# Multi-head cross-attention, masked experts and a routed mixture of experts

A Trainium2 kernel in raw Bass, and a series of changes to it. Each change is traced through the code, then its result is given.

The kernel runs three stages with hand-placed semaphores on the five engines: `attention`, `project_and_experts` and `mixture`. In `attention`, PE interleaves, over the steps of a head before the last, score blocks into `Sb`, halves of score pairs of later heads into `Mb`, and the weighted sums into `Ob`. DVE reduces the pairs to row maxima and splits them into three bfloat16 parts in `m3`, which PE transposes and ACT copies into extra rows of the query stack, and ACT takes the exponentials into four `weights` slots. `project_and_experts` applies the output projection, a norm, four masked experts and a second norm, with PSUM `banks` shared among PE, ACT and DVE. `mixture` routes each token to six of 64 experts, gathers rows by indirect DMA, and adds results back, with the shared expert computed alongside the routing.

## The inputs

The reference program's inputs, by name, type and shape:

~~~text
x: float32 [4, 256, 256]
itok_BxS_13_99985: int32 [4, 256]
ctx_2048: float32 [4, 256, 256]
L0_attn_kv_k: float32 [32, 128, 256]
L0_attn_kv_v: float32 [32, 128, 256]
L0_attn_Wq: float32 [256, 256]
L0_attn_Wo: float32 [256, 256]
L0_ffn_gate_w: float32 [64, 256]
L0_ffn_w_gate_up: float32 [64, 352, 256]
L0_ffn_w_down: float32 [64, 256, 176]
L0_ffn_ws_gate_up: float32 [704, 256]
L0_ffn_ws_down: float32 [256, 352]
~~~

## The kernel

This version passes the check below. Parts that the changes do not touch are left out, as marked.

~~~python
import numpy as np
import concourse.bass as bass
from concourse import mybir
from contextlib import ExitStack
F32 = mybir.dt.float32
BF16 = mybir.dt.bfloat16
I32 = mybir.dt.int32
U32 = mybir.dt.uint32
ALU = mybir.AluOpType
ACT = mybir.ActivationFunctionType
AX = mybir.AxisListType
P = 128
T, D = 1024, 256
DC = D // P
QT = T // P
HEADS, HD = 16, 16
KV = 4096
KT = KV // P
SCALE = 1.0 / 4.0
EPS = 1e-5
GROUPS = [(0, 0), (0, 1), (0, 2), (1, 0), (1, 1), (2, 0)]
RUNS = [(0, 3), (1, 2), (2, 1)]
ROWS = len(GROUPS) * HD
MROWS = 3
RING = 4
AHEAD = 3
HALF = 512
PAIRS = QT * KV // 1024
FIRST_PAIRS = 6
STEPS = 2 * KT
ROWS_AT = (STEPS - 4, STEPS - 1)
STARTED = 3
SLOTS = 4
SG = STEPS // 4
CHS = [1024, 512]
E1 = 4
F1 = 256
VOCAB = 12500
def attention(nc, ctx, a, oT, keep):
    sb = lambda name, shape, dt: ctx.enter_context(nc.sbuf_tensor(name, shape, dt))
    pb = lambda name, shape: ctx.enter_context(nc.psum_tensor(name, shape, F32))
    sem = lambda name: ctx.enter_context(nc.semaphore(name))
    flat = oT[:, :, :].rearrange("p h t -> p (h t)")
# ... lines 44 to 75 left out
    m3 = sb("m3", [P, QT, 3], BF16)
    ident = sb("ident_bf", [P, P], BF16)
    zero = sb("zero", [P, KT * HD], F32)
    Mb = pb("Mb", [P, 2, 1024])
# ... lines 80 to 82 left out
    kparts = nc.dram_tensor("kparts", [3, D, KV], BF16, kind="Internal").ap()
    qparts = nc.dram_tensor("qparts", [3, D, T], BF16, kind="Internal").ap()
# ... lines 85 to 113 left out
    LOADED = 2 * len(RUNS) * 16
    NCHS = [KV // ch for ch in CHS]
    UNITS = [("k", 0), ("k", 1), ("q", 0), ("q", 1)] + [("k", i) for i in range(2, NCHS[0])] + [("q", 2), ("q", 3)]
# ... lines 117 to 121 left out
    TURNS = [(0, 0)] + [turn for u in range(len(UNITS)) for turn in ((u + 1, 0), (u, 1)) if turn[0] < len(UNITS)]
    nth_turn = {turn: n + 1 for n, turn in enumerate(TURNS)}
    RING_OF = [(kind, k) for n in range(STEPS)
# ... lines 125 to 127 left out
    LAST_BANKS = [Sb[:, n, :] for n in range(3)] + [Mb[:, n // 2, n % 2 * HALF:(n % 2 + 1) * HALF] for n in range(4)]
# ... lines 129 to 138 left out
    def _(sp):
# ... lines 140 to 211 left out
        def head(h, b, stack, v):
# ... lines 213 to 215 left out
            if stack:
                sp.wait_ge(s_st, h * STEPS)
                load_stack(h + AHEAD, (b + AHEAD) % RING)
        sp.wait_ge(s_qw, 4 * 16)
# ... lines 220 to 298 left out
    def _(act):
        for u, second in TURNS:
            (kind, i), (src, res, part) = UNITS[u], unit(u)
            if second:
                act.wait_ge(s_rl, nth_turn[u, 0])
                nc.scalar.activation(part[1], res[:, :], ACT.Copy).then_inc(s_hm, 1)
            else:
                if kind == "q":
                    act.wait_ge(s_q, i + 1)
                else:
                    act.wait_ge(s_ksrc[0][i], 16)
                    if i >= 3:
                        act.wait_ge(s_kw[0][i - 3], 16)
                nc.scalar.activation(part[0], src[:, :], ACT.Copy).then_inc(s_hm, 1)
        def move_rows(h, b, half):
            act.wait_ge(s_mt, 2 * h + half + 1)
            nc.scalar.activation(qstack[b][ROWS:ROWS + MROWS, half * HALF:(half + 1) * HALF],
                                 Sb[ROWS:ROWS + MROWS, bank("row", half), :], ACT.Copy).then_inc(s_qm, 1)
        def exps(h, first, end, last=False):
            for n in range(first, end):
                g = n // 4
                act.wait_ge(s_st, STEPS * h + n + 1)
                if n % 4 == 0:
                    act.wait_ge(s_pv, SLOTS + SG * h + g - (SLOTS - 1))
                nc.scalar.activation(weights[:, g % SLOTS, n % 4, :], block_bank(n, last), ACT.Exp, scale=SCALE
                                     ).then_inc(s_exp, 1)
        def move_sums(h, half):
            act.wait_ge(s_pv, SLOTS + SG * h + (half + 1) * SG // 2)
            nc.scalar.activation(oT[:, bass.ds(h, 1), half * HALF:(half + 1) * HALF].rearrange("p o n -> p (o n)"),
                                 Ob[:, :], ACT.Copy).then_inc(s_ot, 1)
        def head(h, b, last):
            exps(h, STARTED, KT + STARTED, last)
            move_sums(h, 0)
            exps(h, KT + STARTED, ROWS_AT[0], last)
            if not last:
                move_rows(h + 1, (b + 1) % RING, 0)
            exps(h, ROWS_AT[0], ROWS_AT[1], last)
            if not last:
                move_rows(h + 1, (b + 1) % RING, 1)
            exps(h, ROWS_AT[1], STEPS, last)
            if not last:
                exps(h + 1, 0, STARTED)
            move_sums(h, 1)
        for half in range(2):
            move_rows(0, 0, half)
        exps(0, 0, STARTED)
        with act.Fori(0, HEADS // RING - 1) as i:
            for b in range(RING):
                head(RING * i + b, b, False)
        for h in range(HEADS - RING, HEADS):
            head(h, h % RING, h == HEADS - 1)
    @block.vector
    def _(dve):
        nc.vector.memset(zero[:, :], 0.0).then_inc(s_zero, 1)
        for u, second in TURNS:
            src, res, part = unit(u)
            if second:
                dve.wait_ge(s_hm, nth_turn[u, 1])
                dve.wait_ge(s_rl, nth_turn[u, 0])
                nc.vector.tensor_tensor(part[2], res[:, :], part[1], ALU.subtract).then_inc(s_rl, 1)
            else:
                dve.wait_ge(s_hm, nth_turn[u, 0])
                if u >= 2:
                    dve.wait_ge(s_rl, nth_turn[u - 2, 1])
                nc.vector.tensor_tensor(res[:, :], src[:, :], part[0], ALU.subtract).then_inc(s_rl, 1)
        def link(ins, count):
            ins.then_inc(s_mch, 1)
            dve.wait_ge(s_mch, count)
        CHAIN = 3
        def high_part(h, first):
            if not first:
                dve.wait_ge(s_mt, 2 * h)
            dve.wait_ge(s_mred, PAIRS * (h + 1))
            link(nc.vector.tensor_reduce(mres[:, :], mx4[:, :, :], AX.X, ALU.max), CHAIN * h + 1)
            nc.vector.tensor_copy(m3[:, :, 0], mres[:, :]).then_inc(s_mch, 1)
        def middle_part(h):
            dve.wait_ge(s_mch, CHAIN * h + 2)
            link(nc.vector.tensor_tensor(mres2[:, :], mres[:, :], m3[:, :, 0], ALU.subtract), CHAIN * h + 3)
            nc.vector.tensor_copy(m3[:, :, 1], mres2[:, :]).then_inc(s_mid, 1)
        def low_part(h):
            dve.wait_ge(s_mid, h + 1)
            nc.vector.tensor_tensor(m3[:, :, 2], mres2[:, :], m3[:, :, 1], ALU.subtract).then_inc(s_m3, 1)
        def maxima(h, first, chain):
            for j in range(PAIRS):
                qt, kc = (j % QT, j // QT) if first else (j // 4, j % 4)
                dve.wait_ge(s_mx, PAIRS * h + j + 1)
                nc.vector.tensor_reduce(mx4[:, qt, kc:kc + 1], Mb[:, j % 2, :], AX.X, ALU.max).then_inc(s_mred, 1)
                if chain and j == 0:
                    middle_part(h - 1)
                if chain and j == 1:
                    low_part(h - 1)
            high_part(h, first)
        maxima(0, True, False)
        middle_part(0)
        low_part(0)
        maxima(1, False, False)
        with dve.Fori(0, HEADS // RING - 1) as i:
            for b in range(RING):
                maxima(RING * i + b + 2, False, True)
        for h in range(HEADS - RING + 2, HEADS):
            maxima(h, False, True)
        middle_part(HEADS - 1)
        low_part(HEADS - 1)
    @block.tensor
    def _(pe):
        pe.wait_ge(s_x, 32)
        for n in range(4):
            c, half = n // 2, n % 2
            for k in range(DC):
                last = nc.tensor.matmul(Qb[n], wqT[:, k, c * P:(c + 1) * P],
                                        xT[:, k, half * HALF:(half + 1) * HALF], start=(k == 0), stop=(k == DC - 1))
            last.then_inc(s_q, 1)
        def pair(h, b, j, u, first):
            if u == 0 and not (first and j < 2):
                pe.wait_ge(s_mred, PAIRS * h + j - 1)
            qt, kc = (j % QT, j // QT) if first else (j // 4, j % 4)
            if first and u == 0 and qt == 0:
                pe.wait_ge(s_first[kc], len(RUNS) * 16)
            k0 = kc * 1024 + u * HALF
            last = nc.tensor.matmul(Mb[:, j % 2, u * HALF:(u + 1) * HALF], qstack[b][0:ROWS, qt * P:(qt + 1) * P],
                                    kstack[b][0:ROWS, k0:k0 + HALF], start=True, stop=True)
            if u == 1:
                last.then_inc(s_mx, 1)
        def max_rows(h, half):
            for qt in range(4):
                last = nc.tensor.matmul(Sb[ROWS:ROWS + MROWS, bank("row", half), qt * P:(qt + 1) * P], m3[:, 4 * half + qt, :],
                                        ident[:, :], start=True, stop=True)
            last.then_inc(s_mt, 1)
        def weigh(h, b, g):
            half, s = g // (SG // 2), g % (SG // 2)
            if s == 0:
                if g == 0:
                    pe.wait_ge(s_v, h + 1)
                pe.wait_ge(s_ot, 2 * h + half + 1)
            pe.wait_ge(s_exp, STEPS * h + 4 * g + 4)
            for c in range(4):
                last = nc.tensor.matmul(Ob[32 * c:32 * c + 32, :], vpad[b % 2][:, 4 * s + c, :],
                                        weights[:, g % SLOTS, c, :], start=(s == 0), stop=(s == SG // 2 - 1),
                                        skip_group_check=True)
            last.then_inc(s_pv, 1)
        def steps(h, b, nth, left, first, end):
            for n in range(first, end):
                half, kt = n // KT, n % KT
                if n in ROWS_AT and left >= 1:
                    if n == ROWS_AT[0]:
                        pe.wait_ge(s_m3, h + 2)
                    part = ROWS_AT.index(n)
                    pe.wait_ge(*bank_free(h, "row", part))
                    max_rows(h + 1, part)
                if n % KT == 0:
                    pe.wait_ge(s_qm, 2 * h + half + 1)
                if left < 1 and n >= 3:
                    if n >= len(LAST_BANKS):
                        pe.wait_ge(s_exp, STEPS * h + n - len(LAST_BANKS) + 1)
                elif not (isinstance(h, int) and h == 0 and n < 3):
                    pe.wait_ge(*bank_free(h, "block", n))
                elif n == 1:
                    pe.wait_ge(s_qm, 2)
                nc.tensor.matmul(block_bank(n, left < 1), kstack[b][:, kt * P:(kt + 1) * P],
                                 qstack[b][:, half * HALF:(half + 1) * HALF], start=True, stop=True
                                 ).then_inc(s_st, 1)
                j = n // 2 + FIRST_PAIRS
                if j < PAIRS and left >= 1:
                    pair(h + 1, (b + 1) % RING, j, n % 2, False)
                elif left >= 2:
                    if j == PAIRS and n % 2 == 0:
                        stacked(b + 2, nth)
                    pair(h + 2, (b + 2) % RING, j - PAIRS, n % 2, False)
                if left >= 1 and n >= 5 and n % 4 == 1:
                    weigh(h, b, n // 4 - 1)
                if left < 1 and n >= 8 and n % 4 == 0:
                    weigh(h, b, n // 4 - 2)
        def stacked(b, nth):
            pe.wait_ge(s_stack[b % RING], LOADED * (nth + b // RING - (b % RING == 0)))
        def head(h, b, nth, left):
            steps(h, b, nth, left, STARTED, STEPS)
            if left >= 1:
                b1, nth1 = (b + 1) % RING, nth + (b + 1) // RING
                steps(h + 1, b1, nth1, left - 1, 0, STARTED - 1)
                weigh(h, b, SG - 1)
                steps(h + 1, b1, nth1, left - 1, STARTED - 1, STARTED)
            else:
                weigh(h, b, SG - 2)
# ... lines 482 to 491 left out
        stacked(1, 1)
        for j in range(FIRST_PAIRS):
            for u in range(2):
                pair(1, 1, j, u, False)
# ... lines 496 to 503 left out
def project_and_experts(nc, ctx, oT, keep):
    sb = lambda name, shape, dt: ctx.enter_context(nc.sbuf_tensor(name, shape, dt))
    sem = lambda name: ctx.enter_context(nc.semaphore(name))
    banks = [ctx.enter_context(nc.psum_tensor(f"bank{i}", [P, 2, HALF], F32)) for i in range(4)]
    x, woT, ctxT, mask, ident = (keep[n] for n in ("x", "woT", "ctxT", "mask", "ident"))
    den = sb("den", [P, 4, P], F32)
    rden = sb("rden", [P, P], F32)
# ... lines 511 to 518 left out
    rstd = sb("rstd", [P, QT], F32)
    x1 = sb("x1", [P, QT, D], F32)
    x1T = sb("x1T", [P, DC, T], F32)
    silu = sb("silu", [P, 2, HALF], F32)
    hid = oT[:, 0:E1 * 2, :].rearrange("p (e f) t -> p e f t", f=2)
    xm = oT[:, E1 * 2:E1 * 4, :].rearrange("p (e c) t -> p e c t", c=DC)
    s_den = sem("s_den")
# ... lines 526 to 546 left out
    SPREAD = T // P
    HT = QT // 2
# ... lines 549 to 554 left out
    def _(sp):
        for g in range(4):
            sp.dma_start(den[:, g, :], oT[32 * g + HD:32 * g + HD + 1, :, :]).then_inc(s_den, 16)
        sp.wait_ge(s_rden, 1)
        for part in range(3):
            sp.dma_start(rrow[part * HEADS:(part + 1) * HEADS, :].rearrange("h (c t) -> h c t", c=SPREAD),
                         rpart[:, part, :]).then_inc(s_rrow, 16)
    @block.gpsimd
    def _(pool):
        for qt in range(QT):
            pool.wait_ge(s_x1T, qt + 1)
            t = slice(qt * P, (qt + 1) * P)
            for e in (2, 3):
                m = mask[:, e, t].rearrange("p (o t) -> p o t", o=1).broadcast_to([P, DC, P])
                nc.gpsimd.tensor_tensor(xm[:, e, :, t], x1T[:, :, t], m, ALU.mult).then_inc(s_xm[1], 1)
                pool.wait_ge(s_xm[1], 2 * qt + e - 1)
    @block.scalar
    def _(act):
        for c in range(DC):
            act.wait_ge(s_u, c + 1)
            nc.scalar.activation(att[:, c, :], banks[c][:, :, :].rearrange("p a n -> p (a n)"), ACT.Copy
                                 ).then_inc(s_uc, 1)
        def root(nth, half):
            h = slice(half * HT, (half + 1) * HT)
            act.wait_ge(s_var, 2 * nth + half + 1)
            nc.scalar.activation(std[:, h], var[:, h], ACT.Sqrt).then_inc(s_std, 1)
        for half in range(2):
            root(0, half)
        for qt in range(QT):
            act.wait_ge(s_tr, qt + 1)
            nc.scalar.activation(x1T[:, :, qt * P:(qt + 1) * P], banks[2 + qt % 2][:, 0, 0:D]
                                 .rearrange("p (c n) -> p c n", c=DC), ACT.Copy).then_inc(s_x1T, 1)
        for n in range(4 * E1):
            act.wait_ge(s_z, n + 1)
            if n >= 2:
                act.wait_ge(s_h, n - 1)
            nc.scalar.activation(silu[:, n % 2, :], banks[n % 4][:, 0, :], ACT.Silu).then_inc(s_si, 1)
        for half in range(2):
            root(1, half)
    @block.vector
    def _(dve):
# ... lines 596 to 610 left out
        for n in range(2 * DC):
            half, c = n // DC, n % DC
            t = slice(half * HALF, (half + 1) * HALF)
            dve.wait_ge(s_r, n + 1)
            nc.vector.tensor_tensor(att[:, c, t], banks[2 + c][:, half, :], att[:, c, t], ALU.mult
                                    ).then_inc(s_att, 1)
        def norm(nth, ready, bank_of, base, out, done):
            for half in range(2):
                tiles = range(half * HT, (half + 1) * HT)
                h = slice(half * HT, (half + 1) * HT)
                for qt in tiles:
                    dve.wait_ge(ready, qt + 1)
                    nc.vector.tensor_tensor(base[:, qt, :], bank_of(qt), base[:, qt, :], ALU.add).then_inc(s_sum, 1)
                    dve.wait_ge(s_sum, nth * QT + qt + 1)
                    link(nc.vector.bn_stats(stats[:, qt, :], base[:, qt, :]), wait=(qt == tiles[-1]))
                for qt in tiles:
                    link(nc.vector.bn_aggr(mv[:, qt, :], stats[:, qt, :]), wait=(qt == tiles[-1]))
                nc.vector.tensor_scalar(var[:, h], mv[:, h, 1], EPS, None, ALU.add).then_inc(s_var, 1)
                dve.wait_ge(s_std, 2 * nth + half + 1)
                link(nc.vector.reciprocal(rstd[:, h], std[:, h]))
                for qt in tiles:
                    nc.vector.tensor_scalar(out[:, qt, :], base[:, qt, :], mv[:, qt, 0:1], rstd[:, qt:qt + 1],
                                            ALU.subtract, ALU.mult).then_inc(done, 1)
        norm(0, s_proj, lambda qt: banks[qt % 2][:, 0, 0:D], x, x1, s_x1)
        for qt in range(QT):
            dve.wait_ge(s_x1T, qt + 1)
            t = slice(qt * P, (qt + 1) * P)
            for e in (0, 1):
                m = mask[:, e, t].rearrange("p (o t) -> p o t", o=1).broadcast_to([P, DC, P])
                nc.vector.tensor_tensor(xm[:, e, :, t], x1T[:, :, t], m, ALU.mult).then_inc(s_xm[0], 1)
        for n, (e, half, f) in enumerate(order_of_z()):
            dve.wait_ge(s_si, n + 1)
            nc.vector.tensor_tensor(hid[:, e, f, half * HALF:(half + 1) * HALF], banks[n % 4][:, 0, :],
                                    silu[:, n % 2, :], ALU.mult).then_inc(s_h, 1)
        dve.wait_ge(s_x1, QT)
        norm(1, s_y, lambda qt: banks[qt % 2][:, 1, 0:D], x1, x, s_x2)
    @block.tensor
    def _(pe):
        for c in range(DC):
            for half in range(2):
                for j in range(2):
                    for q in range(4):
                        last = nc.tensor.matmul(banks[c][32 * q:32 * q + 32, half, :], keep["pick"][:, j, :],
                                                oT[:, 8 * c + 2 * q + j, half * HALF:(half + 1) * HALF],
                                                start=(j == 0), stop=(j == 1), skip_group_check=True)
            last.then_inc(s_u, 1)
        pe.wait_ge(s_rrow, 3 * 16)
        for n in range(2 * DC):
            half, c = n // DC, n % DC
            nc.tensor.matmul(banks[2 + c][:, half, :], keep["spread"][:, 8 * c:8 * c + 8, :]
                             .rearrange("h q m -> h (q m)"), rrow[:, half * HALF:(half + 1) * HALF],
                             start=True, stop=True).then_inc(s_r, 1)
        for qt in range(QT):
            if qt % (QT // 2) == 0:
                pe.wait_ge(s_att, DC * (qt // (QT // 2) + 1))
            if qt >= 2:
                pe.wait_ge(s_sum, qt - 1)
            for c in range(DC):
                last = nc.tensor.matmul(banks[qt % 2][:, 0, 0:D], att[:, c, qt * P:(qt + 1) * P], woT[:, c, :],
                                        start=(c == 0), stop=(c == DC - 1))
            last.then_inc(s_proj, 1)
        for qt in range(QT):
            pe.wait_ge(s_x1, qt + 1)
            if qt >= 2:
                pe.wait_ge(s_x1T, qt - 1)
            for c in range(DC):
                last = nc.tensor.transpose(banks[2 + qt % 2][:, 0, c * P:(c + 1) * P], x1[:, qt, c * P:(c + 1) * P],
                                           ident)
            last.then_inc(s_tr, 1)
        pe.wait_ge(s_x1T, QT)
        for n, (e, half, f) in enumerate(order_of_z()):
            pe.wait_ge(s_xm[e // 2], QT * (half + 1))
            if n >= 4:
                pe.wait_ge(s_h, n - 3)
            for c in range(DC):
                last = nc.tensor.matmul(banks[n % 4][:, 0, :], ctxT[:, e, c, f * P:(f + 1) * P],
                                        xm[:, e, c, half * HALF:(half + 1) * HALF], start=(c == 0), stop=(c == DC - 1))
            last.then_inc(s_z, 1)
        for qt in range(QT):
            if qt % HT == 0:
                pe.wait_ge(s_h, 2 * E1 * (qt // HT + 1))
            if qt >= 2:
                pe.wait_ge(s_sum, QT + qt - 1)
            for e in range(E1):
                for f in range(2):
                    last = nc.tensor.matmul(banks[qt % 2][:, 1, 0:D], hid[:, e, f, qt * P:(qt + 1) * P],
                                            ctxT[:, e, f, :], start=(e == 0 and f == 0), stop=(e == E1 - 1 and f == 1))
            last.then_inc(s_y, 1)
NE, FFN, TOPK = 64, 176, 6
FC = FFN // 2
SF = 2 * FFN
SFC = SF // FC
UNROLL = 4
TILES = -(-((T * TOPK + NE * (P - 1)) // P) // UNROLL) * UNROLL
ALL = TILES + UNROLL
PICKS = QT * TOPK
ROW = D + NE
FP16 = mybir.dt.float16
def mixture(nc, ctx, a, keep, out):
    sb = lambda name, shape, dt: ctx.enter_context(nc.sbuf_tensor(name, shape, dt))
    pb = lambda name, shape: ctx.enter_context(nc.psum_tensor(name, shape, F32))
    sem = lambda name: ctx.enter_context(nc.semaphore(name))
    x2, gateT, swgu, swd, ident, iota, before, upto, onesb, onesf = (keep[n] for n in (
        "x", "gateT", "swgu", "swd", "ident", "iota", "before", "upto", "onesb", "onesf"))
    iota16 = sb("iota16", [P, P], FP16)
    token = sb("token", [P, QT], F32)
    spare = sb("spare", [P, 1], F32)
    zero = sb("zero3", [P, D], F32)
    x2T = sb("x2T", [P, DC, T], F32)
    logits = sb("logits", [P, QT, NE], F32)
    red = sb("red", [P, 4, QT], F32)
# ... lines 722 to 724 left out
    topf = sb("topf", [P, QT, 8], F32)
    chosen = sb("chosen", [P, TOPK, QT, NE], F32)
    place = sb("place", [P, TOPK, QT, NE], F32)
    anyj = sb("anyj", [P, QT, NE], BF16)
    picked = sb("picked", [P, QT, NE], F32)
# ... lines 730 to 736 left out
    slotf = sb("slotf", [P, PICKS], F32)
    sloti = sb("sloti", [P, 3, PICKS], I32)
    rowf = sb("rowf", [P, PICKS], FP16)
    tilef = sb("tilef", [P, PICKS], F32)
    is_row = sb("is_row", [P, PICKS, P], FP16)
    is_tile = sb("is_tile", [P, PICKS, ALL], FP16)
    cfill = sb("cfill", [NE, 2], I32)
    ctilef = sb("ctilef", [NE, 1], F32)
    cend = sb("cend", [NE, 1], F32)
    past = sb("past", [NE, ALL], BF16)
    owner = sb("owner", [1, ALL], I32)
    ownerf = sb("ownerf", [P, ALL], F32)
    lastf = sb("lastf", [1, 1], F32)
    rounds = sb("rounds", [1, 2], I32)
    found = sb("found", [P, ALL], F32)
    empty = sb("empty", [P, ALL], F32)
    source = sb("source", [P, ALL], I32)
    target = sb("target", [P, ALL], I32)
    src = [sb(f"src{r}", [P, 1], I32) for r in range(UNROLL)]
    dst = [sb(f"dst{r}", [P, 1], I32) for r in range(UNROLL)]
    xg = [sb(f"xg{r}", [P, ROW], F32) for r in range(UNROLL)]
    wgu = [sb(f"wgu{r}", [P, DC * 2 * FFN], F32) for r in range(UNROLL)]
    wd = [sb(f"wd{r}", [FC, 2 * D], F32) for r in range(UNROLL)]
    wsel = [sb(f"wsel{b}", [P, NE], F32) for b in range(2)]
    wcol = [sb(f"wcol{b}", [P, 1], F32) for b in range(2)]
    yt = [sb(f"yt{r}", [P, D], F32) for r in range(UNROLL)]
    xgT = [sb(f"xgT{b}", [P, D], F32) for b in range(2)]
    silu = [sb(f"silu{b}", [P, FFN], F32) for b in range(2)]
    hid = [sb(f"hid{b}", [P, FFN], F32) for b in range(2)]
    hidT = [sb(f"hidT{b}", [FC, 2 * P], F32) for b in range(2)]
    ssilu = [sb(f"ssilu{b}", [P, SF], F32) for b in range(2)]
# ... lines 768 to 778 left out
    A = [pb(f"A{b}", [P, HALF]) for b in range(2)]
    G = [pb(f"G{b}", [P, HALF]) for b in range(2)]
    H = [pb(f"H{b}", [P, HALF]) for b in range(2)]
    Y = [pb(f"Y{b}", [P, HALF]) for b in range(2)]
    count_row, count_col, end_col = A[1][:, 0:NE], A[1][0:NE, NE:NE + 1], A[1][0:NE, NE + 1:NE + 2]
    owner_all, found_at = A[1][:, P:P + ALL], A[1][:, 2 * P:2 * P + ALL]
    SHARED = [(G[0], G[1]), (H[1], A[0])]
    rows = nc.dram_tensor("rows", [T, ROW], F32, kind="Internal").ap()
    sums = [nc.dram_tensor(f"sums{b}", [T + P, D], F32, kind="Internal").ap() for b in range(2)]
    by_tile = lambda m: m.rearrange("(q p) d -> p q d", p=P)
    s_po = sem("m_po")
    s_pc = sem("m_pc")
    s_ch = sem("m_ch")
    s_xd = sem("m_xd")
    s_tr = sem("m_tr")
    s_x2T = sem("m_x2T")
    s_lg = sem("m_lg")
    s_sub = sem("m_sub")
# ... lines 797 to 842 left out
    ROUNDS = TILES // UNROLL
    LEAST = T * TOPK // P // UNROLL
    HT = QT // 2
    SPAN = 4
# ... lines 847 to 865 left out
    def added(n, r):
        return 8 * n - (8 * (r % 2) + 16)
    def after(engine, s, value, n, first):
        if not (isinstance(n, int) and n < first):
            engine.wait_ge(s, value)
    @block.sync
    def _(sp):
        sp.dma_start(by_tile(rows[:, 0:D]), x2).then_inc(s_xd, 16)
        sp.dma_start(by_tile(sums[1][0:T, :]), x2).then_inc(s_sum, 16)
        sp.wait_ge(s_pc, 1)
        for b in range(2):
            sp.dma_start(sums[b][T:T + P, :], zero[:, :]).then_inc(s_sum, 16)
        sp.wait_ge(s_wt, 1)
        sp.dma_start(by_tile(rows[:, D:ROW]), weight[:, :, :]).then_inc(s_xd, 16)
        sp.wait_ge(s_row, 2)
        def load_weights(n, r):
            e = sp.value_load(owner[0:1, bass.ds(n, 1)], min_val=0, max_val=NE - 1)
            sp.dma_start(wgu[r][:, :], a["wgu"][bass.ds(e, 1), :, :].rearrange("o p n -> p (o n)")).then_inc(s_w[r], 16)
            sp.dma_start(wd[r][:, :], a["wd"][bass.ds(e, 1), :, :].rearrange("o p n -> p (o n)")).then_inc(s_w[r], 16)
        for r in range(UNROLL):
            load_weights(r, r)
        sp.wait_ge(s_acc, QT)
        sp.dma_start(by_tile(sums[0][0:T, :]), acc[:, :, :]).then_inc(s_sum, 16)
        def step(n, r):
            sp.wait_ge(s_dn, n + 1)
            sp.sem_inc(s_all, 1)
            load_weights(n + UNROLL, r)
        used = steps(sp, step)
        for r in range(UNROLL):
            sp.wait_ge(s_w[r], 32 * (used + 1))
            sp.sem_inc(s_all, 1)
            sp.wait_ge(s_xg[r], 16 * (used + 1))
            sp.sem_inc(s_all, 1)
        for b in range(2):
            sp.wait_ge(s_add[b], 16 * UNROLL // 2 * used)
            sp.sem_inc(s_all, 1)
        for b in range(2):
            q = slice(b * HT, (b + 1) * HT)
            sp.dma_start(acc[:, q, :], by_tile(sums[0][0:T, :])[:, q, :]).then_inc(s_back[b], 16)
            sp.dma_start(acc2[:, q, :], by_tile(sums[1][0:T, :])[:, q, :]).then_inc(s_back[b], 16)
        for b in range(2):
            q = slice(b * HT, (b + 1) * HT)
            sp.wait_ge(s_y[b], HT)
            sp.dma_start(out[:, q, :], acc[:, q, :]).then_inc(s_out, 16)
        sp.wait_ge(s_out, 32)
    @block.gpsimd
    def _(pool):
# ... lines 913 to 921 left out
        pool.sem_inc(s_pc, 1)
        def shared(qt):
            b = qt % 2
            pool.wait_ge(s_ss, 2 * (qt + 1))
            if qt >= 2:
                pool.wait_ge(s_st, qt - 1)
            nc.gpsimd.tensor_tensor(shid[b][:, :], ssilu[b][:, :], sup[b][:, :], ALU.mult).then_inc(s_sh, 1)
            pool.wait_ge(s_sh, qt + 1)
        for qt in range(3):
            shared(qt)
        pool.wait_ge(s_any, 2)
        link(nc.gpsimd.tensor_tensor(picked[:, :, :], scores[:, :, :], anyj[:, :, :], ALU.mult))
        nc.gpsimd.tensor_tensor(weight[:, :, :], picked[:, :, :], red[:, 3, :].rearrange("p (q o) -> p q o", o=1)
                                .broadcast_to([P, QT, NE]), ALU.mult).then_inc(s_wt, 1)
        pool.wait_ge(s_wt, 1)
        for qt in range(3, QT):
            shared(qt)
        def gather(r):
            nc.gpsimd.indirect_dma_start(xg[r][:, :], None, rows, bass.IndirectOffsetOnAxis(ap=src[r][:, :], axis=0)
                                         ).then_inc(s_xg[r], 16)
        pool.wait_ge(s_xd, 32)
        for r in range(UNROLL):
            pool.wait_ge(s_src, r + 1)
            gather(r)
        pool.wait_ge(s_sum, 64)
        def step(n, r):
            pool.wait_ge(s_tx, n + 1)
            pool.wait_ge(s_ws, n + 1)
            pool.wait_ge(s_src, n + UNROLL + 1)
            pool.sem_inc(s_go, 1)
            gather(r)
            pool.wait_ge(s_yc, n + 1)
            pool.wait_ge(s_dst, n + 1)
            after(pool, s_add[r % 2], added(n, r) + 16, n, 2)
            pool.sem_inc(s_go, 1)
            nc.gpsimd.indirect_dma_start(sums[r % 2], bass.IndirectOffsetOnAxis(ap=dst[r][:, :], axis=0), yt[r][:, :], None,
                                         compute_op=ALU.add).then_inc(s_add[r % 2], 16)
# ... lines 959 to 965 left out
    def _(act):
        for qt in range(QT):
            act.wait_ge(s_tr, qt + 1)
            nc.scalar.activation(x2T[:, :, qt * P:(qt + 1) * P], A[qt % 2][:, 0:D]
                                 .rearrange("p (c n) -> p c n", c=DC), ACT.Copy).then_inc(s_x2T, 1)
        act.wait_ge(s_sub, 1)
        nc.scalar.activation(scores[:, :, :], logits[:, :, :], ACT.Exp).then_inc(s_ex, 1)
        def shared_gate(qt):
            b = qt % 2
            gate, up = SHARED[b]
            act.wait_ge(s_sg, 2 * qt + 1)
            if qt >= 2:
                act.wait_ge(s_sh, qt - 1)
            nc.scalar.activation(ssilu[b][:, :], gate[:, 0:SF], ACT.Silu).then_inc(s_ss, 1)
            act.wait_ge(s_sg, 2 * qt + 2)
            nc.scalar.activation(sup[b][:, :], up[:, 0:SF], ACT.Copy).then_inc(s_ss, 1)
        def put_source(n, r):
            nc.scalar.activation(src[r][:, :], source[:, bass.ds(n, 1)], ACT.Copy).then_inc(s_src, 1)
        shared_gate(0)
        shared_gate(1)
        for qt in range(QT):
            act.wait_ge(s_st, qt + 1)
            if qt >= 1:
                act.wait_ge(s_sy, qt)
            nc.scalar.activation(shidT[:, :], H[0][0:FC, :], ACT.Copy).then_inc(s_shT, 1)
            if qt + 2 < QT:
                shared_gate(qt + 2)
            act.wait_ge(s_sy, qt + 1)
            nc.scalar.activation(acc[:, qt, :], Y[0][:, 0:D], ACT.Copy).then_inc(s_acc, 1)
        act.wait_ge(s_idx, 1)
        for r in range(UNROLL):
            put_source(r, r)
        def put_target(n, r):
            after(act, s_add[r % 2], added(n, r), n, UNROLL)
            nc.scalar.activation(dst[r][:, :], target[:, bass.ds(n, 1)], ACT.Copy).then_inc(s_dst, 1)
        def move(n, b):
            act.wait_ge(s_tx, n + 1)
            after(act, s_gu, n - 1, n, 2)
            nc.scalar.activation(xgT[b][:, :], A[b][:, 0:D], ACT.Copy).then_inc(s_xT, 1)
        def gate(n, b):
            act.wait_ge(s_gu, n + 1)
            after(act, s_h, n - 1, n, 2)
            nc.scalar.activation(silu[b][:, :], G[b][:, 0:FFN], ACT.Silu).then_inc(s_si, 1)
        move(0, 0)
        move(1, 1)
        gate(0, 0)
        def step(n, r):
            gate(n + 1, (r + 1) % 2)
            move(n + 2, r % 2)
            act.wait_ge(s_xg[r], 16 * round_of(n, r))
            put_source(n + UNROLL, r)
            put_target(n, r)
        steps(act, step)
        for b in range(2):
# ... lines 1020 to 1022 left out
            if b == 0:
                act.wait_ge(s_shift, 1)
                for qt in range(HT):
                    nc.scalar.activation(acc[:, qt, :], acc[:, qt, :], ACT.Identity, scale=rstd[:, qt:qt + 1],
                                         bias=shift[:, qt:qt + 1]).then_inc(s_y[0], 1)
    @block.vector
    def _(dve):
        order = [0]
        def link(ins, wait=True):
            order[0] += 1
            ins.then_inc(s_ch, 1)
            if wait:
                dve.wait_ge(s_ch, order[0])
        spread = lambda v: v.rearrange("p (q o) -> p q o", o=1).broadcast_to([P, QT, NE])
        dve.wait_ge(s_lg, 1)
        lg = Y[1][:, :].rearrange("p (q e) -> p q e", e=NE)
# ... lines 1039 to 1049 left out
        experts = iota[:, 0:NE].rearrange("p (o e) -> p o e", o=1).broadcast_to([P, QT, NE])
        for j in range(TOPK):
            link(nc.vector.tensor_tensor(chosen[:, j, :, :], experts, spread(topf[:, :, j]), ALU.is_equal),
                 wait=(j == TOPK - 1))
        nc.vector.tensor_reduce(anyj[:, :, :], chosen[:, :, :, :].rearrange("p j q e -> p (q e) j"), AX.X,
                                ALU.max).then_inc(s_any, 1)
# ... lines 1056 to 1100 left out
        nc.vector.scalar_tensor_tensor(out=target[:, :], in0=found[:, :], scalar=-1.0, in1=empty[:, :], op0=ALU.add,
                                       op1=ALU.add).then_inc(s_idx, 1)
        def multiply(n, b):
            dve.wait_ge(s_si, n + 1)
            after(dve, s_th, n - 1, n, 2)
            nc.vector.tensor_tensor(hid[b][:, :], G[b][:, FFN:2 * FFN], silu[b][:, :], ALU.mult).then_inc(s_h, 1)
        multiply(0, 0)
        def step(n, r):
# ... lines 1109 to 1141 left out
            link(nc.vector.reciprocal(rstd[:, h], std[:, h]))
        sums_of(0)
        deviations(0)
        link(nc.vector.tensor_tensor(shift[:, :], mv[:, 0:HT, 0], rstd[:, 0:HT], ALU.mult))
        nc.vector.tensor_scalar(shift[:, :], shift[:, :], -1.0, None, ALU.mult).then_inc(s_shift, 1)
        sums_of(1)
        deviations(1)
        for qt in range(HT, QT):
            nc.vector.tensor_scalar(acc[:, qt, :], acc[:, qt, :], mv[:, qt, 0:1], rstd[:, qt:qt + 1], ALU.subtract,
                                    ALU.mult).then_inc(s_y[1], 1)
    @block.tensor
    def _(pe):
        for qt in range(QT + 2):
            if qt >= 2:
                pe.wait_ge(s_x2T, qt - 1)
            if qt < QT:
                for c in range(DC):
                    last = nc.tensor.transpose(A[qt % 2][:, c * P:(c + 1) * P], x2[:, qt, c * P:(c + 1) * P], ident)
                last.then_inc(s_tr, 1)
            if qt >= 2:
                t = qt - 2
                for c in range(DC):
                    last = nc.tensor.matmul(Y[1][:, t * NE:(t + 1) * NE], x2T[:, c, t * P:(t + 1) * P],
                                            gateT[:, c, :], start=(c == 0), stop=(c == DC - 1))
        last.then_inc(s_lg, 1)
        def shared_gate(qt):
            if qt >= 2:
                pe.wait_ge(s_ss, 2 * (qt - 1))
            for w in range(2):
                for c in range(DC):
                    last = nc.tensor.matmul(SHARED[qt % 2][w][:, 0:SF], x2T[:, c, qt * P:(qt + 1) * P],
                                            swgu[:, c, w * SF:(w + 1) * SF], start=(c == 0), stop=(c == DC - 1))
                last.then_inc(s_sg, 1)
        def shared_turn(qt):
            pe.wait_ge(s_sh, qt + 1)
            if qt >= 1:
                pe.wait_ge(s_shT, qt)
            for f in range(SFC):
                last = nc.tensor.transpose(H[0][0:FC, f * P:(f + 1) * P], shid[qt % 2][:, f * FC:(f + 1) * FC], ident)
            last.then_inc(s_st, 1)
        def shared_down(qt):
            if qt >= 1:
                pe.wait_ge(s_acc, qt)
            pe.wait_ge(s_shT, qt + 1)
            for f in range(SFC):
                last = nc.tensor.matmul(Y[0][:, 0:D], shidT[:, f * P:(f + 1) * P], swd[:, f, :],
                                        start=(f == 0), stop=(f == SFC - 1))
            last.then_inc(s_sy, 1)
        def ranks():
            pe.wait_ge(s_any, 1)
            for qt in range(QT):
                for s in range(qt + 1):
                    nc.tensor.matmul(Y[1][:, qt * NE:(qt + 1) * NE], before if s == qt else onesb, anyj[:, s, :],
                                     start=(s == 0), stop=(s == qt))
            for s in range(QT):
                nc.tensor.matmul(count_row, onesb, anyj[:, s, :], start=(s == 0), stop=(s == QT - 1))
            for s in range(QT):
                last = nc.tensor.matmul(count_col, anyj[:, s, :], onesb[:, 0:1], start=(s == 0), stop=(s == QT - 1))
            last.then_inc(s_rank, 1)
        def find(n):
            pe.wait_ge(s_oh, n // QT + 1 + n + 1)
            nc.tensor.matmul(found_at, is_row[:, n, :], is_tile[:, n, :], start=(n == 0), stop=(n == PICKS - 1)
                             ).then_inc(s_fd, 1)
        SOUGHT = {QT - 3: (0, 2), QT - 2: (2, 3), QT - 1: (3, TOPK)}
        shared_gate(0)
        shared_gate(1)
        for qt in range(QT):
            shared_turn(qt)
            if qt + 2 < QT:
                shared_gate(qt + 2)
            if qt == 1:
                ranks()
            if qt == 2:
                pe.wait_ge(s_ct, 1)
                nc.tensor.matmul(end_col, upto, ctilef[:, :], start=True, stop=True).then_inc(s_ce, 1)
            shared_down(qt)
            if qt == 2:
                pe.wait_ge(s_past, 1)
                nc.tensor.matmul(owner_all, onesb[0:NE, :], past[:, :], start=True, stop=True).then_inc(s_ow, 1)
            for n in range(*(QT * j for j in SOUGHT.get(qt, (0, 0)))):
                find(n)
        pe.wait_ge(s_acc, QT)
        pe.wait_ge(s_idx, 1)
        def turn_rows(n, r, b):
            pe.wait_ge(s_xg[r], 16 * round_of(n, r))
            after(pe, s_xT, n - 1, n, 2)
            for c in range(DC):
                last = nc.tensor.transpose(A[b][:, c * P:(c + 1) * P], xg[r][:, c * P:(c + 1) * P], ident)
            last.then_inc(s_tx, 1)
        def gate_up(n, r, b):
# ... lines 1232 to 1234 left out
            for c in range(DC):
                last = nc.tensor.matmul(G[b][:, 0:2 * FFN], xgT[b][:, c * P:(c + 1) * P],
                                        wgu[r][:, c * 2 * FFN:(c + 1) * 2 * FFN], start=(c == 0), stop=(c == DC - 1))
            last.then_inc(s_gu, 1)
# ... lines 1239 to 1241 left out
        def step(n, r):
# ... lines 1243 to 1245 left out
            for f in range(2):
                last = nc.tensor.transpose(H[b][0:FC, f * P:(f + 1) * P], hid[b][:, f * FC:(f + 1) * FC], ident)
            last.then_inc(s_th, 1)
            r1, r2 = (r + 1) % UNROLL, (r + 2) % UNROLL
# ... lines 1250 to 1253 left out
            for f in range(2):
                last = nc.tensor.matmul(Y[b][:, 0:D], hidT[b][:, f * P:(f + 1) * P], wd[r][:, f * D:(f + 1) * D],
                                        start=(f == 0), stop=(f == 1))
            last.then_inc(s_dn, 1)
        steps(pe, step)
def program(nc, a, out):
    with ExitStack() as whole:
        def kept(name, shape, dt=F32):
            t = whole.enter_context(nc.sbuf_tensor(name, shape, dt))
            return t[tuple(slice(None) for _ in shape)]
        keep = {
# ... lines 1265 to 1267 left out
            "mask": kept("mask", [P, E1, T], BF16),
            "ident": kept("ident", [P, P]),
            "pick": kept("pick", [P, 2, 32]),
            "spread": kept("spread", [3 * HEADS, HEADS, HD], BF16),
            "gateT": kept("gateT", [P, DC, NE]),
            "swgu": kept("swgu", [P, DC, 2 * SF]),
            "swd": kept("swd", [FC, SFC, D]),
# ... lines 1275 to 1279 left out
            "s_ld": whole.enter_context(nc.semaphore("s_ld")),
        }
        with nc.sbuf_tensor("oT", [P, HEADS, T], F32) as oT:
# ... lines 1283 to 1288 left out
def kernel(x, itok_BxS_13_99985, ctx_2048, L0_attn_kv_k, L0_attn_kv_v, L0_attn_Wq, L0_attn_Wo, L0_ffn_gate_w,
# ... lines 1290 to 1314 left out
    a = {n: nc.dram_tensor(n + "_in", v.shape, mybir.dt.from_np(v.dtype), kind="ExternalInput").ap()
         for n, v in arrays.items()}
    out = nc.dram_tensor("out", (P, QT, D), F32, kind="ExternalOutput").ap()
# ... lines 1318 to 1321 left out
~~~

## The check

Each version is built for the chip and then run in the instruction-level simulator with its race detector on. The run must end, and the outputs must be finite and agree with the reference within bounds. A version can fail by a data race (a PSUM bank conflict among them), a semaphore race, a deadlock, NaN or inf, wrong values, a read of memory that it has not written, or a refusal by the build. The simulator fills memory that was never written with NaN and refuses most reads of bytes that still belong to an earlier tile.

## Change 1, to the kernel above

~~~diff
--- before.py
+++ after.py
@@ -26,7 +26,7 @@
 AHEAD = 3
 HALF = 512
 PAIRS = QT * KV // 1024
-FIRST_PAIRS = 6
+FIRST_PAIRS = 5
 STEPS = 2 * KT
 ROWS_AT = (STEPS - 4, STEPS - 1)
 STARTED = 3
@@ -464,7 +464,7 @@
                     if j == PAIRS and n % 2 == 0:
                         stacked(b + 2, nth)
                     pair(h + 2, (b + 2) % RING, j - PAIRS, n % 2, False)
-                if left >= 1 and n >= 5 and n % 4 == 1:
+                if left >= 1 and n >= 6 and n % 4 == 2:
                     weigh(h, b, n // 4 - 1)
                 if left < 1 and n >= 8 and n % 4 == 0:
                     weigh(h, b, n // 4 - 2)
@@ -746,7 +746,6 @@
     past = sb("past", [NE, ALL], BF16)
     owner = sb("owner", [1, ALL], I32)
     ownerf = sb("ownerf", [P, ALL], F32)
-    lastf = sb("lastf", [1, 1], F32)
     rounds = sb("rounds", [1, 2], I32)
     found = sb("found", [P, ALL], F32)
     empty = sb("empty", [P, ALL], F32)
~~~

The change lowers FIRST_PAIRS from 6 to 5, moves the weigh calls in steps, for all heads but the last, one step later, and deletes the buffer lastf. Two things are to be checked: whether the two pairs that release middle_part and low_part are issued before max_rows waits on s_m3, and whether the later weigh calls still cover every group without a cycle among s_exp, s_pv and s_ot.

With `j = n // 2 + FIRST_PAIRS` and the value 5, steps 0 to 53 issue pairs 5 to 31 of head h + 1, and steps 54 to 63 issue pairs 0 to 4 of head h + 2. `maxima(h + 2)` runs `middle_part(h + 1)` after pair 0 and `low_part(h + 1)` after pair 1, whose second matmul belongs to step 57. `pe.wait_ge(s_m3, h + 2)` stands at step 60, so both pairs precede it.

`weigh` is called at n = 6, 10, ..., 62 for groups 0 to 14, and `head` adds `weigh(h, b, SG - 1)`: 16 groups in order. Group g needs exponentials through block 4g + 3, already issued. For a free `weights` slot, ACT needs group g back on `s_pv` only for group g + 4, from block 4g + 16.

Group 7 follows block 34, the last one ACT handles before `move_sums(h, 0)`; that raises `s_ot` for group 8 at step 38. `move_sums(h, 1)` needs group 15, issued before block 2 of the next head, whose group 0 waits at step 6. Each of these waits points to earlier PE work, so no cycle forms.

Verdict: it passes the check.

Result: the version passed the check.

## Change 2, to the kernel above

~~~diff
--- before.py
+++ after.py
@@ -26,7 +26,7 @@
 AHEAD = 3
 HALF = 512
 PAIRS = QT * KV // 1024
-FIRST_PAIRS = 6
+FIRST_PAIRS = 4
 STEPS = 2 * KT
 ROWS_AT = (STEPS - 4, STEPS - 1)
 STARTED = 3
@@ -746,7 +746,6 @@
     past = sb("past", [NE, ALL], BF16)
     owner = sb("owner", [1, ALL], I32)
     ownerf = sb("ownerf", [P, ALL], F32)
-    lastf = sb("lastf", [1, 1], F32)
     rounds = sb("rounds", [1, 2], I32)
     found = sb("found", [P, ALL], F32)
     empty = sb("empty", [P, ALL], F32)
~~~

The change lowers FIRST_PAIRS from 6 to 4, so fewer pairs of a head are issued ahead of its predecessor's steps, and deletes the buffer lastf. Two things are to be checked: whether the pairs that let low_part raise s_m3 are all issued before steps waits on it at ROWS_AT[0], and whether every pair of each head is issued exactly once in the order that maxima reads Mb.

`j = n // 2 + FIRST_PAIRS` reaches 32 at n = 56, so steps 56 and 57 issue pair 0 of head h + 2 and steps 58 and 59 issue pair 1. `maxima(h + 2)` reduces pair 1 and then runs `low_part(h + 1)`, which raises `s_m3` to h + 2. `high_part(h + 1)`, earlier on DVE, needs `s_mt` at 2(h + 1); PE's wait for `s_qm` at step 32 already implies that count. `pe.wait_ge(s_m3, h + 2)` comes at the top of step 60, after all these matmuls are issued, so it can be met.

Steps 0 to 55 issue pairs 4 to 31 of head h + 1, 28 pairs. The four before them are pairs 0 to 3, issued in steps 56 to 63 of the preceding head, or by `for j in range(FIRST_PAIRS)` for head 1. That makes 32, each raising `s_mx` once, at u == 1. Pair j of a head waits for `PAIRS * h + j - 1` on `s_mred`, the reduction of the pair two back in the same half of `Mb`. `PAIRS` is even, so the alternation carries across heads, and the order matches `maxima`.

Verdict: it passes the check.

Result: the version passed the check.

## Change 3, to the kernel above

~~~diff
--- before.py
+++ after.py
@@ -643,7 +643,7 @@
             nc.vector.tensor_tensor(hid[:, e, f, half * HALF:(half + 1) * HALF], banks[n % 4][:, 0, :],
                                     silu[:, n % 2, :], ALU.mult).then_inc(s_h, 1)
         dve.wait_ge(s_x1, QT)
-        norm(1, s_y, lambda qt: banks[qt % 2][:, 1, 0:D], x1, x, s_x2)
+        norm(1, s_y, lambda qt: banks[qt % 2][:, 0, 0:D], x1, x, s_x2)
     @block.tensor
     def _(pe):
         for c in range(DC):
@@ -693,7 +693,7 @@
                 pe.wait_ge(s_sum, QT + qt - 1)
             for e in range(E1):
                 for f in range(2):
-                    last = nc.tensor.matmul(banks[qt % 2][:, 1, 0:D], hid[:, e, f, qt * P:(qt + 1) * P],
+                    last = nc.tensor.matmul(banks[qt % 2][:, 0, 0:D], hid[:, e, f, qt * P:(qt + 1) * P],
                                             ctxT[:, e, f, :], start=(e == 0 and f == 0), stop=(e == E1 - 1 and f == 1))
             last.then_inc(s_y, 1)
 NE, FFN, TOPK = 64, 176, 6
@@ -934,7 +934,7 @@
         nc.gpsimd.tensor_tensor(weight[:, :, :], picked[:, :, :], red[:, 3, :].rearrange("p (q o) -> p q o", o=1)
                                 .broadcast_to([P, QT, NE]), ALU.mult).then_inc(s_wt, 1)
         pool.wait_ge(s_wt, 1)
-        for qt in range(3, QT):
+        for qt in range(3, QT - 1):
             shared(qt)
         def gather(r):
             nc.gpsimd.indirect_dma_start(xg[r][:, :], None, rows, bass.IndirectOffsetOnAxis(ap=src[r][:, :], axis=0)
@@ -943,6 +943,8 @@
         for r in range(UNROLL):
             pool.wait_ge(s_src, r + 1)
             gather(r)
+            if r == 1:
+                shared(QT - 1)
         pool.wait_ge(s_sum, 64)
         def step(n, r):
             pool.wait_ge(s_tx, n + 1)
@@ -982,19 +984,20 @@
         def put_source(n, r):
             nc.scalar.activation(src[r][:, :], source[:, bass.ds(n, 1)], ACT.Copy).then_inc(s_src, 1)
         shared_gate(0)
-        shared_gate(1)
         for qt in range(QT):
+            if qt + 1 < QT - 1:
+                shared_gate(qt + 1)
+            if qt == QT - 1:
+                act.wait_ge(s_idx, 1)
+                for r in range(UNROLL):
+                    put_source(r, r)
+                shared_gate(qt)
             act.wait_ge(s_st, qt + 1)
             if qt >= 1:
                 act.wait_ge(s_sy, qt)
             nc.scalar.activation(shidT[:, :], H[0][0:FC, :], ACT.Copy).then_inc(s_shT, 1)
-            if qt + 2 < QT:
-                shared_gate(qt + 2)
             act.wait_ge(s_sy, qt + 1)
             nc.scalar.activation(acc[:, qt, :], Y[0][:, 0:D], ACT.Copy).then_inc(s_acc, 1)
-        act.wait_ge(s_idx, 1)
-        for r in range(UNROLL):
-            put_source(r, r)
         def put_target(n, r):
             after(act, s_add[r % 2], added(n, r), n, UNROLL)
             nc.scalar.activation(dst[r][:, :], target[:, bass.ds(n, 1)], ACT.Copy).then_inc(s_dst, 1)
@@ -1151,18 +1154,17 @@
                                     ALU.mult).then_inc(s_y[1], 1)
     @block.tensor
     def _(pe):
-        for qt in range(QT + 2):
+        for qt in range(QT):
             if qt >= 2:
                 pe.wait_ge(s_x2T, qt - 1)
-            if qt < QT:
-                for c in range(DC):
-                    last = nc.tensor.transpose(A[qt % 2][:, c * P:(c + 1) * P], x2[:, qt, c * P:(c + 1) * P], ident)
-                last.then_inc(s_tr, 1)
-            if qt >= 2:
-                t = qt - 2
-                for c in range(DC):
-                    last = nc.tensor.matmul(Y[1][:, t * NE:(t + 1) * NE], x2T[:, c, t * P:(t + 1) * P],
-                                            gateT[:, c, :], start=(c == 0), stop=(c == DC - 1))
+            for c in range(DC):
+                last = nc.tensor.transpose(A[qt % 2][:, c * P:(c + 1) * P], x2[:, qt, c * P:(c + 1) * P], ident)
+            last.then_inc(s_tr, 1)
+        pe.wait_ge(s_x2T, QT)
+        for qt in range(QT):
+            for c in range(DC):
+                last = nc.tensor.matmul(Y[1][:, qt * NE:(qt + 1) * NE], x2T[:, c, qt * P:(qt + 1) * P],
+                                        gateT[:, c, :], start=(c == 0), stop=(c == DC - 1))
         last.then_inc(s_lg, 1)
         def shared_gate(qt):
             if qt >= 2:
@@ -1172,14 +1174,13 @@
                     last = nc.tensor.matmul(SHARED[qt % 2][w][:, 0:SF], x2T[:, c, qt * P:(qt + 1) * P],
                                             swgu[:, c, w * SF:(w + 1) * SF], start=(c == 0), stop=(c == DC - 1))
                 last.then_inc(s_sg, 1)
-        def shared_turn(qt):
+        def shared_rest(qt):
             pe.wait_ge(s_sh, qt + 1)
             if qt >= 1:
                 pe.wait_ge(s_shT, qt)
             for f in range(SFC):
                 last = nc.tensor.transpose(H[0][0:FC, f * P:(f + 1) * P], shid[qt % 2][:, f * FC:(f + 1) * FC], ident)
             last.then_inc(s_st, 1)
-        def shared_down(qt):
             if qt >= 1:
                 pe.wait_ge(s_acc, qt)
             pe.wait_ge(s_shT, qt + 1)
@@ -1198,23 +1199,23 @@
             for s in range(QT):
                 last = nc.tensor.matmul(count_col, anyj[:, s, :], onesb[:, 0:1], start=(s == 0), stop=(s == QT - 1))
             last.then_inc(s_rank, 1)
+        shared_gate(0)
         def find(n):
             pe.wait_ge(s_oh, n // QT + 1 + n + 1)
             nc.tensor.matmul(found_at, is_row[:, n, :], is_tile[:, n, :], start=(n == 0), stop=(n == PICKS - 1)
                              ).then_inc(s_fd, 1)
-        SOUGHT = {QT - 3: (0, 2), QT - 2: (2, 3), QT - 1: (3, TOPK)}
-        shared_gate(0)
-        shared_gate(1)
+        SOUGHT = {4: (0, 1), 5: (1, 3), 6: (3, TOPK)}
         for qt in range(QT):
-            shared_turn(qt)
-            if qt + 2 < QT:
-                shared_gate(qt + 2)
-            if qt == 1:
-                ranks()
+            if qt + 1 < QT - 1:
+                shared_gate(qt + 1)
+            if qt == QT - 1:
+                shared_gate(qt)
             if qt == 2:
                 pe.wait_ge(s_ct, 1)
                 nc.tensor.matmul(end_col, upto, ctilef[:, :], start=True, stop=True).then_inc(s_ce, 1)
-            shared_down(qt)
+            shared_rest(qt)
+            if qt == 1:
+                ranks()
             if qt == 2:
                 pe.wait_ge(s_past, 1)
                 nc.tensor.matmul(owner_all, onesb[0:NE, :], past[:, :], start=True, stop=True).then_inc(s_ow, 1)
~~~

The change puts the second norm's matmul outputs in half 0 of banks and reorders the shared expert's work around the first gathers. Two things are to be checked: whether the s_h wait before those matmuls covers the last reads of banks[0] and banks[1] half 0, and whether shared(QT - 1), put_source and shared_gate wait on s_src, s_idx and s_ss without a cycle.

Each half of `banks[i]` holds 512 float32 values, one 2 KiB PSUM bank. The sixteen z results go to `banks[n % 4][:, 0, :]`, so half 0 of `banks[0]` last takes n = 12 and half 0 of `banks[1]` takes n = 13. ACT reads each for `ACT.Silu`, and DVE reads it again before raising `s_h` to n + 1. The matmuls for qt = 0 now write `banks[qt % 2][:, 0, 0:D]` once `s_h` is 8. PE's strongest earlier wait, `pe.wait_ge(s_h, n - 3)` at n = 15, asks for 12, while the product of n = 12 makes 13.

So PE may write half 0 of `banks[0]` while ACT's Silu for n = 12, ordered only behind its own z and `s_h` at 11, still reads there. The Trainium skill's PSUM page calls two engines on one bank and quadrant at once a collision; the matmul also overwrites z 12.

In `mixture`, `SOUGHT` ends at turn 6. ACT then runs `put_source` before `shared_gate(7)`, and Pool gathers twice before `shared(QT - 1)`; PE's gate 7 needs only `s_ss` at 12. That order closes no circle, but the bank race remains.

Verdict: it fails with a data race.

Result: the version failed with a data race.

~~~text
PsumBankConflict: PSUM bank conflict (core 0): Activation READ(bank0) and the earlier PE WRITE(bank0) both use PSUM bank 0, partitions 0-31, and nothing orders them: the earlier instruction is PE instruction #3312 and engine Activation is only synchronized with PE instructions through #3302. Two engines may not access one 2048-byte PSUM bank within the same 32-partition quadrant at the same time, reads included and whether or not their bytes overlap (here partitions 0-127 on PE and 0-127 on Activation): the bank is one single-ported RAM per partition and the hardware does not arbitrate. On trn2 the NEFF runs to completion and NRT reports TRAINIUM_NC_ERROR_TYPE_PSUM_COLLISION (NRT_EXEC_COMPLETED_WITH_ERR, code 1004), a colliding read can return corrupted data and a colliding Activation or DVE write is mostly dropped; measured for every pairing of a PE write, an Activation read or write and a DVE read or write in one block, clean across quadrants and across banks. Order the two with a semaphore wait, or put them on different banks. (neuron-cc's scheduler fences such pairs, in a pass concourse does not run; Tile serializes the accesses to each PSUM bank.)
[cut]
~~~
